# A change to a kernel

A Trainium2 kernel in raw Bass. Each change is traced through the code before it is run; then its result is given, and at the end why.

## The inputs

From the reference program:

~~~python
kernel_name = 'mk_adaln_ffn_d1_seqx_r2_4e4282'
~~~

The reference program's inputs, by name, type and shape:

~~~text
x: float32 [8, 512, 512]
cond_256: float32 [8, 128]
L0_cond_q_right: float32 [4, 128]
L0_cond_spectral_gate: float32 [1, 1, 1, 128]
L0_ffn_gate_w: float32 [8, 512]
L0_ffn_w1: float32 [8, 512, 512]
L0_ffn_w2: float32 [8, 512, 512]
~~~

## The kernel

This version passes the check below. Parts that the changes do not touch are left out, as marked.

~~~python
import numpy as np
from contextlib import ExitStack
import concourse.bass as bass
from concourse import mybir
FP32 = mybir.dt.float32
F32R = mybir.dt.float32r
FP16 = mybir.dt.float16
U32 = mybir.dt.uint32
I32 = mybir.dt.int32
ALU = mybir.AluOpType
ACT = mybir.ActivationFunctionType
AX = mybir.AxisListType
P = 128
B, T_SEQ, D = 8, 512, 512
N = B * T_SEQ
NT = N // P
E, F = 8, 512
CAP = N // E
C4 = D // P
F4 = F // P
S4 = CAP // P
LAST = E - 1
TG = 512
NG = N // TG
TPG = TG // P
# ... lines 26 to 33 stand in the diff
ZW = 3 * E
UNASSIGNED = 16.0
SPARE = CAP
NEPS = 1e-8
THRESHOLD = 0.9
KEY_ULP = 2.0 ** -23
ABOVE = 2.0 ** -24 * (1 + 2.0 ** -20)
G8, G9 = 2.0 ** -8, 2.0 ** -9
WIDTH, WIDTH1 = 0.25, 0.125
BINS = ([(0.0, 0.0 - G9)] + [(31 * k * G8, 31 * k * G8 - G9) for k in range(1, 8)]
        + [(1.25, 1.5 - G9), (447 * G8, 447 * G8 - G9), (2.25, 682 * G8), (745 * G8, 745 * G8 - G9), (3.375, 3.75 - G9),
# ... lines 45 to 51 stand in the diff
NL = TL * E
def table(*columns):
    spans, at = {}, 0
    for name, width in columns:
        spans[name] = (at, at + width)
# ... lines 57 to 66 stand in the diff
NQ = QS + 32
SA = [[1, -1, -1, -1], [1, 1, -1, 1], [1, 1, 1, -1], [1, -1, 1, 1]]
SB = [[1, 1, 1, 1], [-1, 1, -1, 1], [-1, 1, 1, -1], [-1, -1, 1, 1]]
def build(nc, xt_d, x_d, small_d, w1_d, w2_d, cf_d, cg_d, ca_d, ch_d, out_d):
    probs_d = nc.dram_tensor("probs_scratch", (N * ZW, 1), FP32, kind="Internal").ap()
    ctx = ExitStack()
    with ctx:
        ctx.enter_context(nc.allow_low_precision(reason="counts up to 256 are exact in float16"))
        def sb(name, shape, dt=FP32):
            return ctx.enter_context(nc.sbuf_tensor(name, shape, dt))
        def sem(name):
            return ctx.enter_context(nc.semaphore(name))
        cf = sb("cf", [P, NCF])
        cg = sb("cg", [P, NCG])
        ca = sb("ca", [P, NCA], FP16)
        ch = sb("ch", [P, NCH], FP16)
        small = sb("small", [P, NQ])
        cfv = lambda k: cf[:, CF[k][0]:CF[k][1]]
        cgv = lambda k: cg[:, CG[k][0]:CG[k][1]]
        cav = lambda k: ca[:, CA[k][0]:CA[k][1]]
        chv = lambda k: ch[:, CH[k][0]:CH[k][1]]
# ... lines 88 to 95 left out
        region = sb("region", [P, XRING * C4 * TG])
        xt = region[:, :].rearrange("p (r c n) -> p r c n", r=XRING, c=C4 // 2)
        probs = sb("probs", [P, NT, ZW])
        key = sb("key", [P, NT, E])
        cent = sb("cent", [P, 2, TPG * 2, E])
        key16 = sb("key16", [P, TPG * 2, E], FP16)
        rmax = sb("rmax", [P, 2, TPG * 2])
# ... lines 103 to 120 stand in the diff
        incl = sb("incl", [P, E, 2, NT], FP16)
        rows = sb("rows", [P, E, 2, NR], FP16)
        begin = sb("begin", [P, E, 2])
        after = [sb(f"after{i}", [P, 2, CAP], FP16) for i in range(2)]
        before_slot = sb("before_slot", [P, S4, NT], FP16)
# ... lines 126 to 141 left out
        hf = sb("hf", [P, 2, CAP])
# ... lines 143 to 145 left out
        ysb = sb("ysb", [P, S4, D])
        warm = sb("warm", [P, 1])
        ahead = xg[0][:, 0, :].bitcast(FP16)[:, 0:2 * TPG * 2 * E * (E - 1)].rearrange("p (b t e k) -> p b t e k", b=2, e=E, k=E - 1)
        mass = xg[0][:, 1, 0:TPG * 2 * E * (E - 1)].rearrange("p (t e k) -> p t e k", e=E, k=E - 1)
        lev = [sb("lev", [P, TPG * 2, NL], FP16)[:, :, :],
               xg[0][:, 2:4, :].rearrange("p s d -> p (s d)").bitcast(FP16)[:, 0:TPG * 2 * NL].rearrange("p (t l) -> p t l", l=NL)]
        parts = hf[:, :, 0:2 * P]
        diag = ysb[:, :, :].rearrange("p s d -> p (s d)").rearrange("p (q c) -> p q c", c=P)
        bank = [ctx.enter_context(nc.psum_tensor(f"bank{i}", [P, 512], FP32)) for i in range(8)]
        xbank, hbank, ybank = [bank[i] for i in (0, 1, 7, 0)], bank[2:4], bank[4:6]
        vbank = bank[6][:, 0:S4 * NR].rearrange("p (s r) -> p s r", r=NR)
        x0bank = lambda s, js: bank[5 if js.start else (0, 1, 4, 5)[s]][:, :].rearrange("p (c n) -> p c n", c=C4)
        pbank, lbank, rbank, nbank = bank[1:3], [bank[0], bank[3]], bank[4:6], bank[7]
        fbank, kbank, cbank, obank, dbank = [bank[i] for i in (0, 3, 4, 5)], bank[6], bank[1:3], bank[3], bank[7]
        HALF = CAP // 2
# ... lines 161 to 168 stand in the diff
        w2_in = sem("w2_in")
        out_base, probs_out = sem("out_base"), sem("probs_out")
        squares, roots = sem("squares"), sem("roots")
        rot_ready, diag_ready, fold_mm = sem("rot_ready"), sem("diag_ready"), sem("fold_mm")
        gate_folded, parts_mm, parts_ev, logits_mm = sem("gate_folded"), sem("parts_mm"), sem("parts_ev"), sem("logits_mm")
        dve_step, blank_ready = sem("dve_step"), sem("blank_ready")
# ... lines 175 to 181 stand in the diff
            sem(n) for n in ("incl_ready", "off_mm", "rows_mm", "rows_ready", "begin_ready"))
        after_ready, v_mm, gath_ready, slots_ready = (sem(n) for n in ("after_ready", "v_mm", "gath_ready", "slots_ready"))
        xg_in = [[sem(f"xg_in{b}{i}") for i in range(S4)] for b in range(2)]
        score_in = [sem(f"score_in{i}") for i in range(2)]
        xt_mm, x_hi, x_lo = sem("xt_mm"), sem("x_hi"), sem("x_lo")
        w1_term, w1_rot, w1_hi, w1_lo = sem("w1_term"), sem("w1_rot"), sem("w1_hi"), sem("w1_lo")
        w2_hi, w2_lo = sem("w2_hi"), sem("w2_lo")
        h_mm, h_act, h_hi, h_lo = sem("h_mm"), sem("h_act"), sem("h_hi"), sem("h_lo")
        y_mm, y_ev = sem("y_mm"), sem("y_ev")
        added = [sem(f"added{i}") for i in range(S4)]
# ... lines 192 to 237 left out
        def _(pool):
# ... lines 239 to 255 left out
            def scatter(e, s):
# ... lines 257 to 260 left out
                pool.indirect_dma_start(out_d, bass.IndirectOffsetOnAxis(scat[:, e, s:s + 1], 0), ysb[:, s, :], None,
                                        compute_op=ALU.add if e < LAST else ALU.bypass).then_inc(added[s], 16)
            def gather_sums():
                pool.wait_ge(xt_mm, X0 + C4 * (LAST - 1))
                for k in range(S4):
                    pool.wait_ge(added[k], 16 * LAST)
                for s in range(S4):
                    pool.indirect_dma_start(xg[E % 2][:, s, :], None, out_d,
                                            bass.IndirectOffsetOnAxis(scat[:, LAST, s:s + 1], 0)).then_inc(xg_in[E % 2][s], 16)
            gather_x(0)
            gather_x(1)
            pool.wait_ge(probs_out, 16)
            gather_scores(0)
            for e in range(E):
# ... lines 275 to 285 left out
        def _(act):
# ... lines 287 to 293 left out
            def w1_high(e, j):
                act.wait_ge(w1_rot, C4 * e + j + 1)
                if e >= 2:
                    act.wait_ge(h_mm, F4 * (e - 1))
                nc.scalar.activation(w1h[e % 2][:, j, :], w1rot[:, j, :], ACT.Copy).then_inc(w1_hi, 1)
            def w2_high(e):
                act.wait_ge(w2_in, 16 * (e + 1))
                if e >= 2:
                    act.wait_ge(y_mm, S4 * (e - 1))
                nc.scalar.activation(w2h[e % 2][:, :, :], w2raw[:, :, :], ACT.Copy).then_inc(w2_hi, 1)
# ... lines 304 to 330 left out
            def diagonal(j):
# ... lines 332 to 336 left out
                last.then_inc(diag_ready, 1)
            def part_out(c):
# ... lines 339 to 341 left out
                nc.scalar.activation(parts[:, c % 2, :], pbank[c % 2][:, 0:2 * P], ACT.Copy).then_inc(parts_ev, 1)
# ... lines 343 to 345 left out
            def w1_folded(j):
                act.wait_ge(fold_mm, j + 1)
# ... lines 348 to 399 stand in the diff
                    w1_high(1, 1)
# ... lines 401 to 412 stand in the diff
                    continue
                if more:
                    w1_high(e + 1, 1)
                    w1_first(e + 1, 2)
                hidden(e, 3)
                if more:
                    x_high(e + 1, 0)
# ... lines 420 to 429 stand in the diff
                    if e + 2 < E:
                        w1_first(e + 2, 0)
                    y_out(e, 3)
        @block.vector
        def _(dve):
            steps = [0]
            def then(ins):
                steps[0] += 1
                ins.then_inc(dve_step, 1)
                dve.wait_ge(dve_step, steps[0])
            def rotate_w1(e, j):
                dst = w1rot[:, j, :]
                dve.wait_ge(w1_term, C4 * (e - 1) + j + 1)
                for i in range(1, C4):
                    ins = nc.vector.scalar_tensor_tensor(dst, w1raw[:, e % 2, i, :], rot[:, j, i:i + 1], dst,
# ... lines 445 to 456 left out
            def x_low(e, j):
                dve.wait_ge(x_hi, X0 + C4 * (e - 1) + j + 1)
                nc.vector.tensor_tensor(xl[:, j, :], xbank[j][:, :], xh[:, j, :].bitcast(FP32),
                                        ALU.subtract).then_inc(x_lo, 1)
            def x_low0(s):
                for done, js in zip(X0_DONE[s], X0_PARTS[s]):
                    dve.wait_ge(x_hi, done)
                    last = nc.vector.tensor_tensor(xl[:, js, s * P:(s + 1) * P], x0bank(s, js)[:, js],
                                                   xh[:, js, s * P:(s + 1) * P].bitcast(FP32), ALU.subtract)
                last.then_inc(x_lo, 1)
            def h_low(e, f):
                n = F4 * e + f
                dve.wait_ge(h_hi, n + 1)
                nc.vector.tensor_tensor(tiled(hl, e, f), paired(hf[:, n % 2, :], e), tiled(hh, e, f).bitcast(FP32),
                                        ALU.subtract).then_inc(h_lo, 1)
            def slots_after(e):
                if e < 2:
# ... lines 474 to 480 stand in the diff
                    for m in range(2):
                        last = nc.vector.tensor_scalar(after[e % 2][:, m, cs], chv("iota")[:, cs], first[:, m:m + 1], None, ALU.is_ge)
                    last.then_inc(after_ready, 1)
            def rows_of_slots(e, s0, s1):
# ... lines 485 to 487 left out
                nc.vector.tensor_tensor(gath[:, e, s0:s1], tabg[:, s0:s1], vbank[:, s0:s1, NT], ALU.add).then_inc(gath_ready, 1)
            def slot_tables(e):
                dve.wait_ge(v_mm, e + 2)
                rows_of_slots(e, *((S4 // 2, S4) if e == 0 else (0, S4)))
                then(nc.vector.tensor_tensor(tabf[:, :], tabg[:, :], vbank[:, :, NT], ALU.add))
                then(nc.vector.tensor_scalar(tabg[:, :], tabf[:, :], float(N - 1), None, ALU.min))
                nc.vector.tensor_scalar(pidx[:, e, :], tabg[:, :], float(ZW), float(e), ALU.mult, ALU.add)
                then(nc.vector.scalar_tensor_tensor(tabx[:, :], tabf[:, :], float(N), cgv("slot"), ALU.is_ge, ALU.mult))
                nc.vector.tensor_tensor(scat[:, e, :], tabf[:, :], tabx[:, :], ALU.add).then_inc(slots_ready, 1)
            def count_tokens(e0, e1, edges=tb):
                w = e1 - e0
                flat = lambda x: x[:, e0:e1].rearrange("p e m t -> p (e m t)")
                for m, op in enumerate((ALU.is_lt, ALU.is_equal)):
                    ins = nc.vector.tensor_tensor(mask[:, e0:e1, m, :], key[:, :, e0:e1].rearrange("p t e -> p e t"),
                                                  edges[:, e0:e1].unsqueeze(2).to_broadcast([P, w, NT]), op)
                then(ins)
                nc.vector.tensor_tensor_scan(flat(incl), seg[:, 0:w * 2 * NT], flat(mask), 0.0, ALU.mult,
                                             ALU.add).then_inc(incl_ready, 1)
# ... lines 506 to 541 left out
            def assign(c):
# ... lines 543 to 557 left out
                nc.vector.tensor_scalar(left[:, :, :], csum[:, :, :], THRESHOLD, UNASSIGNED, ALU.is_ge,
                                        ALU.mult).then_inc(prob_ready, 1)
                dve.wait_ge(prob_ready, c + 1)
            def order_keys(c):
# ... lines 562 to 568 left out
                if c >= 2:
                    dve.wait_ge(lev_mm, c - 1)
            def key_levels(c, h):
                ts = slice(h * TPG, (h + 1) * TPG)
                nc.vector.tensor_tensor(lev[c % 2][:, ts].rearrange("p t (l e) -> p t l e", e=E),
                                        cav("levels").rearrange("p (l e) -> p l e", e=E).unsqueeze(1).to_broadcast([P, TPG, TL, E]),
                                        key16[:, ts, :].unsqueeze(2).to_broadcast([P, TPG, TL, E]), ALU.is_gt).then_inc(lev_ready, 1)
            def close_keys(c):
                sl = slice(*CHUNKS[c])
                nc.vector.tensor_tensor(key[:, sl], key[:, sl], left[:, :, :], ALU.max).then_inc(key_ready, 1)
                dve.wait_ge(key_ready, c + 1)
            centre(0)
            for c in range(len(CHUNKS)):
                assign(c)
                order_keys(c)
                key_levels(c, 0)
                if c + 1 < len(CHUNKS):
                    centre(c + 1)
# ... lines 587 to 682 stand in the diff
                if more:
                    rotate_w1(e + 1, 3)
                    x_low(e + 1, 2)
# ... lines 686 to 691 stand in the diff
                if s == 0:
                    dve.wait_ge(score_in[LAST % 2], 16 * S4 * (LAST // 2 + 1))
                dve.wait_ge(added[s], 16 * LAST)
                dve.wait_ge(xg_in[E % 2][s], 16 * (E // 2 + 1))
                nc.vector.scalar_tensor_tensor(ysb[:, s, :], ybank[n % 2][:, :], score[:, LAST % 2, s:s + 1], xg[E % 2][:, s, :],
                                               ALU.mult, ALU.add).then_inc(y_ev, 1)
# ... lines 698 to 700 left out
        def _(pe):
            ident = cfv("ident")
# ... lines 703 to 709 stand in the diff
                    if e == 0 and s % 2 == 0:
                        pe.wait_ge(after_ready, 1 + s // 2)
                    if e == 0 and s == 2:
                        last.then_inc(v_mm, 1)
                        keep_clock(2, cbank[1])
                        pe.wait_ge(gath_ready, 1)
                    for m in range(2):
                        last = nc.tensor.matmul(vbank[:, s, :], after[e % 2][:, m, s * P:(s + 1) * P], rows[:, e, m, :],
                                                start=(m == 0), stop=(m == 1))
                last.then_inc(v_mm, 1)
            def transpose_x(e, chunks):
                for s in range(S4):
                    pe.wait_ge(xg_in[e % 2][s], 16 * (e // 2 + 1))
                for j in chunks:
                    if j == 0:
# ... lines 725 to 730 stand in the diff
                        last = nc.tensor.transpose(xbank[j][:, s * P:(s + 1) * P], xg[e % 2][:, s, j * P:(j + 1) * P], ident)
                    last.then_inc(xt_mm, 1)
            def transpose_x0(s):
                pe.wait_ge(xg_in[0][s], 16)
                for js in X0_PARTS[s]:
                    for j in range(C4)[js]:
                        last = nc.tensor.transpose(x0bank(s, js)[:, j, :], xg[0][:, s, j * P:(j + 1) * P], ident)
                    last.then_inc(xt_mm, 1)
            def keep_clock(n, spare, blank=None):
                at, row = (cav("ones"), chv("iota")) if blank is None else (blank[:, 0:P], blank)
                for _ in range(n):
                    nc.tensor.matmul(spare[:, :], at, row, start=True, stop=True)
# ... lines 743 to 746 left out
            def layer1(e, f):
                if f == 0:
                    pe.wait_ge(w1_lo, C4 * (e + 1))
# ... lines 750 to 759 left out
                for j in range(C4):
                    if f == 0:
                        pe.wait_ge(x_lo, C4 * e + j + 1)
                    last = nc.tensor.matmul(dst, w1h[e % 2][:, j, fs], xl[:, j, :], start=False, stop=(j == C4 - 1))
# ... lines 764 to 771 stand in the diff
                if n >= 2:
                    pe.wait_ge(h_act, n - 1)
                ns = slice(HALF * (n // 2), HALF * (n // 2 + 1))
                for i in range(2):
                    f = 2 * (n % 2) + i
# ... lines 777 to 782 stand in the diff
                        nc.tensor.matmul(dst, w1l[0][:, j, fs], xh[:, j, ns], start=False, stop=False)
                    if n % 2 == 0 and i == 0:
                        pe.wait_ge(x_lo, S4 // 2 * (1 + n // 2))
                    for j in range(C4):
                        last = nc.tensor.matmul(dst, w1h[0][:, j, fs], xl[:, j, ns], start=False, stop=(j == C4 - 1))
                last.then_inc(h_mm, 1)
# ... lines 789 to 823 left out
            def count_ahead(c):
                pe.wait_ge(ahead_ready, c + 1)
                for k in range(E - 1):
                    last = nc.tensor.matmul(rbank[c % 2][:, 0:TPG * 2 * E], cav("same"), ahead[:, c % 2, :, :, k],
                                            start=(k == 0), stop=(k == E - 2))
                last.then_inc(rank_mm, 1)
# ... lines 830 to 841 left out
            def folds(q0, q1):
                for q in range(q0, q1):
                    fold(q // C4, q % C4)
# ... lines 845 to 848 left out
            for c in range(len(CHUNKS)):
# ... lines 850 to 862 left out
                if c == 2:
# ... lines 864 to 894 stand in the diff
                starts_out = starts_of(n, e0, e1)
# ... lines 896 to 915 stand in the diff
            keep_clock(1, cbank[1])
            for e in range(E):
                if e == 0:
# ... lines 919 to 936 stand in the diff
                if e == 0:
                    layer2(e, 1)
                if e + 1 < E:
# ... lines 940 to 945 stand in the diff
    cg = np.zeros((P, NCG), np.float32)
    ca = np.zeros((P, NCA), np.float16)
# ... lines 948 to 965 stand in the diff
    ca[:, slice(*CA["levels"])] = np.repeat([at for at, _ in BINS[1:]], E)[None]
    ch[:, slice(*CH["iota"])] = np.arange(CAP)[None]
    above = p[:, None] == p[None] - 1
    corner = (p[:, None] == P - 1) & (p[None] == 0)
    ch[:, slice(*CH["diff"])] = np.eye(P) - above
    ch[:, slice(*CH["shift"])] = above
    ch[:, slice(*CH["nwrap"])] = -1.0 * corner
# ... lines 973 to 979 stand in the diff
    import concourse.bacc as bacc
    from concourse.bass_utils import run_bass_kernel_spmd
    rows = np.concatenate([np.asarray(x).reshape(N, D), np.zeros((P, D), np.float32)])
    xt = np.ascontiguousarray(rows[0:N].reshape(P, NG // 2, 2, TPG, 2, C4 // 2, P).transpose(1, 4, 6, 5, 3, 2, 0))
# ... lines 984 to 987 left out
    signs = np.broadcast_to(np.concatenate([np.ravel(SA), np.ravel(np.transpose(SB))]).astype(np.float32), (P, 32))
    small = np.ascontiguousarray(np.concatenate(
        [cond, right, np.asarray(L0_cond_spectral_gate).reshape(P, 1), cond[:, xor.ravel()], right[:, xor.ravel()], gw, signs],
        axis=1))
    w1 = np.ascontiguousarray(np.asarray(L0_ffn_w1).reshape(E, F, C4, P).transpose(0, 3, 2, 1))
    w2 = np.ascontiguousarray(np.asarray(L0_ffn_w2).reshape(E, D, F4, P).transpose(0, 3, 2, 1))
    cf, cg, ca, ch = shape_constants()
# ... lines 995 to 1003 left out
~~~

## The check

Each version is built for the chip and then run in the instruction-level simulator with its race detector on. The run must end, and the outputs must be finite and agree with the reference within bounds. A version can fail by a data race, a semaphore race, a deadlock, NaN or inf, wrong values, a read of memory that it has not written, or a refusal by the build. The simulator fills memory that was never written with NaN and refuses most reads of bytes that still belong to an earlier tile.

## Change 1, to the kernel above

~~~diff
--- before.py
+++ after.py
@@ -26,8 +26,10 @@
 CHUNKS = ((0, 8), (8, 16), (16, 24), (24, 32))
 GW = 32
 XRING = 4
-KV, KA = 4, 3
-KT = KV + KA
+SETS, SE = 2, E // 2
+KP = 2
+KC = 4
+KT = KP * KC
 ROUNDS = 7
 TC = P // E
 NR = NT + 1
@@ -45,7 +47,7 @@
            (4.375, 1228 * G8), (5.375, 1493 * G8), (6.375, 1755 * G8), (7.375, 2015 * G8), (8.5, 8.5 - WIDTH)])
 TL = len(BINS) - 1
 SPLIT = 1.25
-EARLY = 13 * N // 16
+EARLY = 11 * N // 16
 X0_PARTS = ((slice(0, C4),), (slice(0, 2), slice(2, C4)), (slice(0, C4),), (slice(0, C4),))
 X0_DONE = ((1,), (2, 3), (4,), (5,))
 X0 = X0_DONE[-1][-1]
@@ -57,10 +59,10 @@
         at += width
     return spans, at
 CF, NCF = table(("ident", P))
-CG, NCG = table(("sel", E), ("slot", S4), ("start", KT), ("need", KT), ("step", ROUNDS * KT), ("offset", ROUNDS * KT),
-                ("tops", NL))
+CG, NCG = table(("sel", E), ("slot", S4), ("first", SETS * KC), ("second", SETS * KC), ("need", SETS * KT),
+                ("step", ROUNDS * SETS * KC), ("delta", ROUNDS * SETS * KC), ("tops", TL * SE))
 CA, NCA = table(("same", P), ("ones", P), ("levels", NL))
-CH, NCH = table(("iota", CAP), ("chunks", P), ("lower", P), ("diff", P), ("shift", P), ("nwrap", P), ("wrap", P),
+CH, NCH = table(("iota", CAP), ("chunks", KP * P), ("lower", P), ("diff", P), ("shift", P), ("nwrap", P), ("wrap", P),
                 ("rowbase", 2))
 QA, QB, QG = 13, 29, 45
 QS = QG + E * C4
@@ -103,18 +105,18 @@
         rsum = sb("rsum", [P, 2, TPG * 2])
         csum = sb("csum", [P, TPG * 2, E])
         left = sb("left", [P, TPG * 2, E])
-        below = sb("below", [P, NL])
-        top = sb("top", [P, 1])
-        keys = sb("keys", [P, N // TC])
-        hits = region[:, 0:KT * N // TC // 2].bitcast(FP16).rearrange("p (k n) -> p k n", k=KT)
-        base = sb("base", [P, 2, KT])
-        thr = sb("thr", [P, 2, KT])
-        nxt = sb("nxt", [P, KT])
-        cnt = sb("cnt", [P, 2, KT], FP16)
+        below = sb("below", [P, TL, SE])
+        level_counts = sb("level_counts", [P, NL])
+        top = sb("top", [P, SETS])
+        keys = sb("keys", [P, SETS, N // TC])
+        hits = region[:, S4 * D:S4 * D + KC * N // TC // 2].bitcast(FP16).rearrange("p (k n) -> p k n", k=KC)
+        thr = sb("thr", [P, 2, KC])
+        nxt = sb("nxt", [P, KC])
+        cnt = sb("cnt", [P, 2, KC], FP16)
         passed = sb("passed", [P, KT])
         best = sb("best", [P, 1])
         edge = sb("edge", [P, 2])
-        scale = sb("scale", [P, 3])
+        scale = sb("scale", [P, SETS, 3])
         tb = sb("tb", [P, E])
         mask = sb("mask", [P, E, 2, NT], FP16)
         seg = sb("seg", [P, E * 2 * NT], FP16)
@@ -161,8 +163,16 @@
         halved = lambda a, n: a[:, 2 * (n % 2):2 * (n % 2) + 2, HALF * (n // 2):HALF * (n // 2 + 1)]
         tiled = lambda a, e, n: halved(a, n) if e == 0 else a[:, n, :]
         paired = lambda a, e: a.rearrange("p (f n) -> p f n", f=2) if e == 0 else a
-        starts_of = lambda n, e0, e1: (obank[:, 0:2 * (e1 - e0)] if n == 0 else
-                                       dbank[:, 512 - 2 * (e1 - e0):512]).rearrange("p (e m) -> p e m", m=2)
+        starts_of = lambda n, e0, e1: (obank[:, 0:2 * (e1 - e0)], dbank[:, 504:504 + 2 * (e1 - e0)],
+                                       kbank[:, 192:192 + 2 * (e1 - e0)])[n].rearrange("p (e m) -> p e m", m=2)
+        steps_of = lambda n, w: (dbank, dbank, kbank[:, 256:512])[n][:, 0:2 * w * NT].rearrange("p (e m t) -> p e m t", m=2, t=NT)
+        edges_of = lambda q: kbank[:, 160:160 + SE]
+        set_keys = [kbank[:, 0:N // TC], kbank[:, N // TC:2 * N // TC]]
+        set_counts = lambda q, r: (cbank[r % 2][:, 0:KT] if q == 0 else
+                                   (dbank[:, 400 + KT * (r % 2):400 + KT * (r % 2 + 1)] if r in (0, 1, 4, 5) else
+                                    kbank[:, 176:176 + KT]))
+        first_thr = lambda q, r: cgv("first")[:, KC * q:KC * (q + 1)] if r == 0 else thr[:, r % 2, :]
+        done = lambda q, r: ROUNDS * q + r + 1
         small_in, cf_in, cg_in, ca_in, ch_in = (sem(n) for n in ("small_in", "cf_in", "cg_in", "ca_in", "ch_in"))
         xt_in = [sem(f"xt_in{i}") for i in range(XRING)]
         w1_in = [sem(f"w1_in{i}") for i in range(2)]
@@ -175,7 +185,7 @@
         centred, exped, prob_ready = sem("centred"), sem("exped"), sem("prob_ready")
         ahead_ready, rank_mm = sem("ahead_ready"), sem("rank_mm")
         lev_ready, lev_mm = sem("lev_ready"), sem("lev_mm")
-        key_ready, key_mm = sem("key_ready"), sem("key_mm")
+        key_ready, key_mm, keys_out = sem("key_ready"), sem("key_mm"), sem("keys_out")
         thr_ready, cnt_v, cnt_a, cnt_mm = sem("thr_ready"), sem("cnt_v"), sem("cnt_a"), sem("cnt_mm")
         base_ready, tb_mm = sem("base_ready"), sem("tb_mm")
         incl_ready, off_mm, rows_mm, rows_ready, begin_ready = (
@@ -348,52 +358,70 @@
                 nc.scalar.activation(w1rot[:, j, :], fbank[j][:, :], ACT.Copy).then_inc(w1_rot, 1)
             def rows_out(n, e0, e1):
                 act.wait_ge(rows_mm, n + 1)
-                w = e1 - e0
-                nc.scalar.activation(rows[:, e0:e1, :, 0:NT],
-                                     dbank[:, 0:2 * w * NT].rearrange("p (e m t) -> p e m t", m=2, t=NT),
-                                     ACT.Copy).then_inc(rows_ready, 1)
-                if n == 1:
+                nc.scalar.activation(rows[:, e0:e1, :, 0:NT], steps_of(n, e1 - e0), ACT.Copy).then_inc(rows_ready, 1)
+                if n >= 1:
                     nc.scalar.activation(begin[:, e0:e1], starts_of(n, e0, e1), ACT.Copy).then_inc(begin_ready, 1)
+            def signs(q, r, cols):
+                act.wait_ge(thr_ready, done(q, r))
+                if q + r >= 2:
+                    act.wait_ge(cnt_mm, done(q, r) - 2)
+                for c in cols:
+                    last = nc.scalar.activation(hits[:, c, :], keys[:, q, :], ACT.Sign, bias=first_thr(q, r)[:, c:c + 1],
+                                                accum_out=cnt[:, r % 2, c:c + 1])
+                if cols[-1] == KC - 1:
+                    last.then_inc(cnt_a, 1)
             for c in range(len(CHUNKS)):
                 part_out(c)
                 exp(c)
                 if c < 2:
                     diagonal(2 * c)
                     diagonal(2 * c + 1)
+            act.wait_ge(cg_in, 16)
             for r in range(ROUNDS):
-                act.wait_ge(thr_ready, r + 1)
-                if r >= 2:
-                    act.wait_ge(cnt_mm, r - 1)
-                for k in range(KV, KT):
-                    last = nc.scalar.activation(hits[:, k, :], keys[:, :], ACT.Sign, bias=thr[:, r % 2, k:k + 1],
-                                                accum_out=cnt[:, r % 2, k:k + 1])
-                last.then_inc(cnt_a, 1)
-                if r % 2 == 1:
-                    w1_folded(r // 2)
-                elif r >= 2:
+                signs(0, r, (2, 3))
+                if r == 0:
+                    act.wait_ge(lev_mm, len(CHUNKS))
+                    nc.scalar.activation(level_counts[:, :], nbank[:, 0:NL], ACT.Copy).then_inc(keys_out, 1)
+                elif r == 1:
+                    nc.scalar.activation(keys[:, 1, :], set_keys[1], ACT.Copy).then_inc(keys_out, 1)
+                elif r in (2, 4):
+                    w1_folded(r // 2 - 1)
+                elif r in (3, 5):
                     w1_high(0, r // 2 - 1)
+            signs(1, 0, (0, 1, 2, 3))
+            rows_out(0, 0, 2)
+            w1_folded(2)
+            w1_high(0, 2)
+            w2_high(0)
+            signs(1, 1, (0, 1, 2, 3))
             w1_folded(3)
             w1_high(0, 3)
-            rows_out(0, 0, 2)
-            w2_high(0)
             nc.scalar.activation(warm[:, :], cfv("ident")[:, 0:1], ACT.Gelu)
             x_high0(0)
             x_high0(1)
+            signs(1, 2, (0, 1, 2, 3))
             for e in range(E):
                 more = e + 1 < E
                 hidden(e, 0)
                 if e == 0:
                     x_high0(2)
                     x_high0(3)
-                    rows_out(1, 2, E)
+                    rows_out(1, 2, SE)
                     w1_first(1, 0)
+                if e == 2:
+                    rows_out(2, SE, E)
                 if more:
                     w1_first(e + 1, 1)
+                if e == 1:
+                    signs(1, 5, (0, 1))
                 hidden(e, 1)
                 if more:
                     w1_high(e + 1, 0)
+                if e == 1:
+                    signs(1, 5, (2, 3))
                 hidden(e, 2)
                 if e == 0:
+                    signs(1, 3, (0, 1, 2, 3))
                     hidden(0, 3)
                     x_high(1, 0)
                     x_high(1, 1)
@@ -401,12 +429,14 @@
                     w1_first(1, 2)
                     w1_first(1, 3)
                     y_out(0, 0)
+                    signs(1, 4, (0, 1))
                     w1_high(1, 2)
                     x_high(1, 2)
                     x_high(1, 3)
                     y_out(0, 1)
                     w1_high(1, 3)
                     w2_high(1)
+                    signs(1, 4, (2, 3))
                     y_out(0, 2)
                     w1_first(2, 0)
                     y_out(0, 3)
@@ -420,10 +450,14 @@
                     x_high(e + 1, 1)
                     w1_first(e + 1, 3)
                     w1_high(e + 1, 2)
+                    if e == 1:
+                        signs(1, 6, (0, 1))
                     y_out(e, 0)
                     x_high(e + 1, 2)
                     x_high(e + 1, 3)
                     w1_high(e + 1, 3)
+                    if e == 1:
+                        signs(1, 6, (2, 3))
                     y_out(e, 1)
                     w2_high(e + 1)
                     y_out(e, 2)
@@ -474,7 +508,7 @@
                     dve.wait_ge(off_mm, 1)
                     first = starts_of(0, 0, 2)[:, e]
                 else:
-                    dve.wait_ge(begin_ready, 1)
+                    dve.wait_ge(begin_ready, 1 if e < SE else 2)
                     dve.wait_ge(v_mm, e)
                     first = begin[:, e]
                 for cs in (slice(0, HALF), slice(HALF, CAP)) if e == 0 else (slice(0, CAP),):
@@ -587,96 +621,141 @@
                 key_levels(c, 1)
                 close_keys(c)
                 dve.wait_ge(lev_ready, 2 * (c + 1))
-            table = lambda k, r: cgv(k)[:, r * KT:(r + 1) * KT]
+            def table(k, q, r=0, n=KC):
+                at = n * (r * SETS + q)
+                return cgv(k)[:, at:at + n]
+            def find_top(q, counts):
+                of_set = counts.rearrange("p (l e) -> p l e", e=E)[:, :, SE * q:SE * (q + 1)]
+                then(nc.vector.scalar_tensor_tensor(below[:, :, :], of_set, float(CAP),
+                                                    cgv("tops").rearrange("p (l e) -> p l e", e=SE), ALU.is_lt, ALU.mult,
+                                                    accum_out=top[:, q:q + 1]))
+                then(nc.vector.tensor_scalar(scale[:, q, 0:1], top[:, q:q + 1], SPLIT, -2.0, ALU.is_ge, ALU.add))
+            def scale_keys(q, raw):
+                nc.vector.tensor_scalar(keys[:, q, :], raw, top[:, q:q + 1], scale[:, q, 0:1], ALU.subtract,
+                                        ALU.mult).then_inc(thr_ready, 1)
+            def scale_back(q):
+                nc.vector.tensor_scalar(scale[:, q, 1:2], scale[:, q, 0:1], 3.0, -0.5 if q == 0 else 0.5, ALU.add, ALU.mult)
+                nc.vector.tensor_scalar(scale[:, q, 2:3], scale[:, q, 0:1], 3.0, -0.5 * KEY_ULP, ALU.add, ALU.mult)
+            def count_passed(q, r):
+                dve.wait_ge(cnt_mm, done(q, r))
+                then(nc.vector.scalar_tensor_tensor(passed[:, :], set_counts(q, r), 0.0, table("need", q, 0, KT), ALU.add,
+                                                    ALU.is_ge, accum_out=best[:, :]))
+            def next_thr(q, r):
+                ahead_of = table("second", q) if r == 0 else nxt[:, :]
+                nc.vector.scalar_tensor_tensor(thr[:, (r + 1) % 2, :], table("step", q, r), best[:, :], ahead_of, ALU.mult,
+                                               ALU.add).then_inc(thr_ready, 1)
+                dve.wait_ge(thr_ready, done(q, r + 1))
+            def move_on(q, r):
+                there = nc.vector.tensor_tensor(nxt[:, :], thr[:, (r + 1) % 2, :], table("delta", q, r), ALU.add)
+                if r + 2 == ROUNDS:
+                    then(there)
+                    nc.vector.tensor_scalar(edge[:, 0:1], nxt[:, 0:1], scale[:, q, 1:2], top[:, q:q + 1], ALU.mult, ALU.add)
+            def close_edge(q):
+                nc.vector.scalar_tensor_tensor(edge[:, 1:2], scale[:, q, 2:3], best[:, :], edge[:, 0:1],
+                                               ALU.mult, ALU.add).then_inc(base_ready, 1)
+            def step_set(q, r):
+                count_passed(q, r)
+                if r + 1 < ROUNDS:
+                    next_thr(q, r)
+                    move_on(q, r)
+                else:
+                    close_edge(q)
             dve.wait_ge(cg_in, 16)
-            nc.vector.tensor_copy(base[:, 0, :], cgv("start"))
-            nc.vector.tensor_tensor(thr[:, 0, :], cgv("start"), table("offset", 0), ALU.add)
             dve.wait_ge(lev_mm, len(CHUNKS))
-            then(nc.vector.scalar_tensor_tensor(below[:, :], nbank[:, 0:NL], float(CAP), cgv("tops"), ALU.is_lt, ALU.mult,
-                                                accum_out=top[:, :]))
+            find_top(0, nbank[:, 0:NL])
             dve.wait_ge(key_mm, 1)
-            then(nc.vector.tensor_scalar(scale[:, 0:1], top[:, :], SPLIT, -2.0, ALU.is_ge, ALU.add))
-            nc.vector.tensor_scalar(keys[:, :], kbank[:, 0:N // TC], top[:, 0:1], scale[:, 0:1], ALU.subtract,
-                                    ALU.mult).then_inc(thr_ready, 1)
+            scale_keys(0, set_keys[0])
             dve.wait_ge(thr_ready, 1)
             for r in range(ROUNDS):
-                now, new = r % 2, (r + 1) % 2
                 if r >= 2:
                     dve.wait_ge(cnt_mm, r - 1)
-                for k in range(KV):
-                    last = nc.vector.tensor_scalar(hits[:, k, :], keys[:, :], thr[:, now, k:k + 1], None, ALU.is_ge, ALU.add,
-                                                   accum_out=cnt[:, now, k:k + 1])
+                for c in (0, 1):
+                    last = nc.vector.tensor_scalar(hits[:, c, :], keys[:, 0, :], first_thr(0, r)[:, c:c + 1], None, ALU.is_ge,
+                                                   ALU.add, accum_out=cnt[:, r % 2, c:c + 1])
                 last.then_inc(cnt_v, 1)
                 if r == 0:
-                    nc.vector.tensor_scalar(scale[:, 1:2], scale[:, 0:1], 3.0, -0.5, ALU.add, ALU.mult)
-                    nc.vector.tensor_scalar(scale[:, 2:3], scale[:, 0:1], 3.0, -0.5 * KEY_ULP, ALU.add, ALU.mult)
+                    scale_back(0)
                 else:
-                    then(nc.vector.scalar_tensor_tensor(base[:, now, :], table("step", r - 1), best[:, :], base[:, new, :],
-                                                        ALU.mult, ALU.add))
+                    move_on(0, r - 1)
+                if r == 2:
+                    dve.wait_ge(keys_out, 2)
+                    find_top(1, level_counts[:, :])
+                if r == 4:
+                    scale_back(1)
+                count_passed(0, r)
                 if r + 1 < ROUNDS:
-                    nc.vector.tensor_tensor(nxt[:, :], base[:, now, :], table("offset", r + 1), ALU.add)
+                    next_thr(0, r)
                 else:
-                    nc.vector.tensor_scalar(edge[:, 0:1], base[:, now, 0:1], scale[:, 1:2], top[:, 0:1], ALU.mult, ALU.add)
-                dve.wait_ge(cnt_mm, r + 1)
-                then(nc.vector.scalar_tensor_tensor(passed[:, :], cbank[now][:, 0:KT], 0.0, cgv("need"), ALU.add,
-                                                    ALU.is_ge, accum_out=best[:, :]))
-                if r + 1 < ROUNDS:
-                    nc.vector.scalar_tensor_tensor(thr[:, new, :], table("step", r), best[:, :], nxt[:, :], ALU.mult,
-                                                   ALU.add).then_inc(thr_ready, 1)
-                    dve.wait_ge(thr_ready, r + 2)
-                else:
-                    nc.vector.scalar_tensor_tensor(edge[:, 1:2], scale[:, 2:3], best[:, :], edge[:, 0:1],
-                                                   ALU.mult, ALU.add).then_inc(base_ready, 1)
+                    close_edge(0)
+            scale_keys(1, keys[:, 1, :])
             w1_low(0, 0, 1)
             dve.wait_ge(tb_mm, 1)
             dve.wait_ge(ch_in, 16)
-            count_tokens(0, 2, kbank)
-            nc.vector.tensor_copy(tb[:, :], kbank[:, 0:E])
+            count_tokens(0, 2, edges_of(0))
+            nc.vector.tensor_copy(tb[:, 0:SE], edges_of(0))
             nc.vector.tensor_copy(rows[:, :, :, NT], chv("rowbase").unsqueeze(1).to_broadcast([P, E, 2])).then_inc(rows_ready, 1)
             slots_after(0)
             dve.wait_ge(v_mm, 1)
             rows_of_slots(0, 0, S4 // 2)
             w1_low(0, 1, 2)
             slot_tables(0)
+            step_set(1, 0)
             slots_after(1)
             w1_low(0, 2, 3)
             slot_tables(1)
+            step_set(1, 1)
             w1_low(0, 3, C4)
             x_low0(0)
             x_low0(1)
-            count_tokens(2, E)
+            count_tokens(2, SE)
             w2_low(0)
             for e in range(E):
                 more, later = e + 1 < E, e + 2 < E
                 if e >= 1:
                     w2_low(e)
+                if e == 2:
+                    dve.wait_ge(tb_mm, 2)
+                    nc.vector.tensor_copy(tb[:, SE:E], edges_of(1)).then_inc(dve_step, 1)
+                    steps[0] += 1
+                    dve.wait_ge(dve_step, steps[0])
+                    count_tokens(SE, E)
                 if e >= 1 and more:
                     rotate_w1(e + 1, 0)
-                if e >= 1 and later:
+                if e >= 1 and later and e != 2:
                     slots_after(e + 2)
+                if e == 1:
+                    step_set(1, 4)
                 h_low(e, 0)
                 if e == 0:
                     x_low0(2)
                     x_low0(3)
+                    step_set(1, 2)
                     slots_after(2)
                     rotate_w1(1, 0)
                 elif more:
                     rotate_w1(e + 1, 1)
                 h_low(e, 1)
-                if later:
+                if e == 2:
+                    slots_after(4)
+                elif later:
                     slot_tables(e + 2)
                 if e == 0:
                     rotate_w1(1, 1)
                 h_low(e, 2)
+                if e == 1:
+                    step_set(1, 5)
                 if e == 0:
                     h_low(0, 3)
                     x_low(1, 0)
                     x_low(1, 1)
+                    step_set(1, 3)
                     rotate_w1(1, 2)
                 elif more:
                     rotate_w1(e + 1, 2)
                 if e >= 1:
                     h_low(e, 3)
+                if e == 2:
+                    slot_tables(4)
                 if e >= 1 and more:
                     x_low(e + 1, 0)
                     x_low(e + 1, 1)
@@ -686,6 +765,8 @@
                     x_low(e + 1, 3)
                 if more:
                     w1_low(e + 1, 0, C4)
+                if e == 1:
+                    step_set(1, 6)
             def y_sum(s):
                 n = S4 * LAST + s
                 dve.wait_ge(y_mm, n + 1)
@@ -703,7 +784,7 @@
             def slot_rows(e):
                 if e >= 1:
                     pe.wait_ge(after_ready, e + 2)
-                pe.wait_ge(rows_ready, 2 if e < 2 else 3)
+                pe.wait_ge(rows_ready, 2 + (e + 2) // 4)
                 if e >= 1:
                     pe.wait_ge(slots_ready, e)
                 for s in range(S4):
@@ -725,6 +806,8 @@
                         pe.wait_ge(x_lo, C4 * e)
                     elif j == 2 and e == 1:
                         pe.wait_ge(rows_ready, 3)
+                    elif j == 2 and e == 2:
+                        pe.wait_ge(thr_ready, done(1, 6))
                     elif j == 3:
                         pe.wait_ge(x_lo, C4 * e + 1)
                     for s in range(S4):
@@ -764,8 +847,6 @@
                 last.then_inc(h_mm, 1)
             def layer1_half(n):
                 if n == 0:
-                    pe.wait_ge(w1_lo, C4)
-                if n == 0:
                     pe.wait_ge(x_hi, X0_DONE[1][0])
                 if n == 2:
                     pe.wait_ge(x_hi, X0)
@@ -777,6 +858,8 @@
                     fs = slice(f * P, (f + 1) * P)
                     dst = hbank[n % 2][:, i * HALF:(i + 1) * HALF]
                     for j in range(C4):
+                        if n == 0 and i == 0:
+                            pe.wait_ge(w1_lo, j + 1)
                         if n == 0 and i == 0 and j == 2:
                             pe.wait_ge(x_hi, X0_DONE[1][1])
                         nc.tensor.matmul(dst, w1h[0][:, j, fs], xh[:, j, ns], start=(j == 0), stop=False)
@@ -864,31 +947,41 @@
                     count_ahead(c - 1)
                 logits_by_token(c)
             count_levels(2)
-            keep_clock(7, kbank, blank)
-            count_ahead(3)
+            keep_clock(1, kbank, blank)
             pe.wait_ge(diag_ready, C4)
             pe.wait_ge(w1_in[0], 16)
             pe.wait_ge(centred, len(CHUNKS) - 1)
-            folds(0, 2)
+            folds(0, 1)
+            count_ahead(3)
+            folds(1, 3)
             count_levels(3)
-            def turn_keys(h):
-                pe.wait_ge(key_ready, 2 * (h + 1))
-                return nc.tensor.transpose(kbank[:, h * P:(h + 1) * P],
-                                           key[:, h * TC:(h + 1) * TC, :].rearrange("p t e -> p (t e)"), ident)
+            def turn_keys(q):
+                pe.wait_ge(key_ready, len(CHUNKS))
+                for h in range(2):
+                    of_set = key[:, h * TC:(h + 1) * TC, SE * q:SE * (q + 1)].unsqueeze(2).to_broadcast([P, TC, KP, SE])
+                    last = nc.tensor.transpose(set_keys[q][:, h * P:(h + 1) * P], of_set, ident)
+                last.then_inc(key_mm, 1)
+            def count_keys(q, r):
+                if q == 0:
+                    pe.wait_ge(cnt_v, r + 1)
+                pe.wait_ge(cnt_a, done(q, r))
+                for k in range(KP):
+                    last = nc.tensor.matmul(set_counts(q, r)[:, k * KC:(k + 1) * KC], chv("chunks")[:, k * P:(k + 1) * P],
+                                            cnt[:, r % 2, :], start=True, stop=True)
+                last.then_inc(cnt_mm, 1)
+            def spread_edge(q):
+                pe.wait_ge(base_ready, q + 1)
+                nc.tensor.matmul(edges_of(q), edge[:, 1:2].to_broadcast([P, P]), cgv("sel")[:, 0:SE],
+                                 start=True, stop=True).then_inc(tb_mm, 1)
             turn_keys(0)
-            turn_keys(1).then_inc(key_mm, 1)
+            turn_keys(1)
             pe.wait_ge(ch_in, 16)
             for r in range(ROUNDS):
-                folds(2 + 2 * r, 4 + 2 * r)
-                pe.wait_ge(cnt_v, r + 1)
-                pe.wait_ge(cnt_a, r + 1)
-                nc.tensor.matmul(cbank[r % 2][:, 0:KT], chv("chunks"), cnt[:, r % 2, :],
-                                 start=True, stop=True).then_inc(cnt_mm, 1)
+                folds(3 if r == 0 else 4 + r, 5 + r)
+                count_keys(0, r)
             keep_clock(2, nbank)
-            pe.wait_ge(base_ready, 1)
-            nc.tensor.matmul(kbank[:, 0:E], edge[:, 1:2].to_broadcast([P, P]), cgv("sel"),
-                             start=True, stop=True).then_inc(tb_mm, 1)
-            keep_clock(4, nbank)
+            spread_edge(0)
+            folds(11, 12)
             def count_before(n, e0, e1):
                 pe.wait_ge(incl_ready, n + 1)
                 w = e1 - e0
@@ -896,20 +989,22 @@
                 ends = incl[:, e0:e1, :, NT - 1]
                 nc.tensor.matmul(starts_out, chv("lower"), ends, start=True, stop=False)
                 nc.tensor.matmul(starts_out[:, :, 1], cav("ones"), ends[:, :, 0], start=False, stop=True).then_inc(off_mm, 1)
-                steps_out = dbank[:, 0:2 * w * NT].rearrange("p (e m t) -> p e m t", m=2, t=NT)
+                steps_out = steps_of(n, w)
                 ends = incl[:, e0:e1, :, NT - 1:NT].to_broadcast([P, w, 2, NT])
                 nc.tensor.matmul(steps_out, chv("diff"), incl[:, e0:e1], start=True, stop=False)
                 nc.tensor.matmul(steps_out, chv("shift"), ends, start=False, stop=False)
                 nc.tensor.matmul(steps_out[:, :, 1, :], chv("nwrap"), incl[:, e0:e1, 0, :], start=False, stop=False)
                 nc.tensor.matmul(steps_out[:, :, 1, :], chv("wrap"), ends[:, :, 0, :],
                                  start=False, stop=True).then_inc(rows_mm, 1)
-            pe.wait_ge(w1_rot, C4)
             count_before(0, 0, 2)
             keep_clock(1, cbank[1])
             slot_rows(0)
-            keep_clock(9, cbank[1])
+            pe.wait_ge(rows_ready, 2)
+            count_keys(1, 0)
+            folds(12, 16)
             slot_rows(1)
-            keep_clock(5, cbank[1])
+            count_keys(1, 1)
+            keep_clock(2, cbank[1])
             transpose_x0(0)
             keep_clock(3, cbank[1])
             transpose_x0(1)
@@ -919,18 +1014,28 @@
                     layer1_half(0)
                     transpose_x0(2)
                     transpose_x0(3)
-                    count_before(1, 2, E)
+                    count_before(1, 2, SE)
+                    count_keys(1, 2)
                     layer1_half(1)
                     layer1_half(2)
                     slot_rows(2)
                     layer1_half(3)
+                    count_keys(1, 3)
                 else:
                     layer1(e, 0)
+                    if e == 1:
+                        count_keys(1, 4)
+                    if e == 2:
+                        count_before(2, SE, E)
                     layer1(e, 1)
-                    if e + 2 < E:
+                    if e + 2 < E and e != 2:
                         slot_rows(e + 2)
                     layer1(e, 2)
                     layer1(e, 3)
+                    if e == 1:
+                        count_keys(1, 5)
+                    if e == 2:
+                        slot_rows(4)
                 if e + 1 < E:
                     transpose_x(e + 1, (0, 1))
                 layer2(e, 0)
@@ -940,6 +1045,10 @@
                     transpose_x(e + 1, (2, 3))
                 for s in range(2 if e == 0 else 1, S4):
                     layer2(e, s)
+                    if e == 1 and s == 2:
+                        count_keys(1, 6)
+                    if e == 1 and s == 3:
+                        spread_edge(1)
 def shape_constants():
     p = np.arange(P)
     cf = np.zeros((P, NCF), np.float32)
@@ -948,18 +1057,24 @@
     ch = np.zeros((P, NCH), np.float16)
     cf[:, slice(*CF["ident"])] = np.eye(P)
     cg[:, slice(*CG["sel"])] = p[:, None] == np.arange(E)[None]
-    k = np.arange(KT)
-    act = k >= KV
-    sign = np.where(act, -1.0, 1.0)
     lead = WIDTH1 - G9
     tops = np.array([o + WIDTH1 - lead if at < SPLIT else o + WIDTH - 2 * lead for at, o in BINS])
-    cg[:, slice(*CG["start"])] = -2 * lead * sign
-    cg[:, slice(*CG["need"])] = np.where(act, 2.0 * CAP - N, CAP)
-    for r in range(ROUNDS):
-        step = WIDTH * float(KT + 1) ** -(r + 1)
-        cg[:, CG["step"][0] + r * KT:CG["step"][0] + (r + 1) * KT] = sign * step
-        cg[:, CG["offset"][0] + r * KT:CG["offset"][0] + (r + 1) * KT] = sign * ((k + 1) * step - act * KEY_ULP / 2)
-    cg[:, slice(*CG["tops"])] = np.repeat(np.diff(tops), E)[None] * (np.arange(NL)[None] % E == p[:, None] % E)
+    column = np.arange(KC)
+    taker = np.stack([column >= KC // 2, column >= 0])
+    sign = np.where(taker, -1.0, 1.0)
+    member, part = p % SE, p % KT // SE
+    rank = column[None, :] * KP + part[:, None] + 1
+    step = [WIDTH * float(KT) ** -(r + 1) for r in range(ROUNDS)]
+    offset = np.stack([sign * (rank[:, None, :] * w - taker * KEY_ULP / 2) for w in step], axis=1)
+    start = np.broadcast_to(-2 * lead * sign, (P, SETS, KC))
+    need = np.where(np.tile(taker, (1, KP)), 2.0 * CAP - N, CAP)
+    cg[:, slice(*CG["first"])] = (start + offset[:, 0]).reshape(P, -1)
+    cg[:, slice(*CG["second"])] = (start + offset[:, 1]).reshape(P, -1)
+    cg[:, slice(*CG["need"])] = need.reshape(1, -1)
+    cg[:, slice(*CG["step"])] = np.broadcast_to(np.stack([sign * w for w in step]).reshape(1, -1), (P, ROUNDS * SETS * KC))
+    delta = np.concatenate([offset[:, 2:] - offset[:, 1:-1], -offset[:, -1:], offset[:, 0:1]], axis=1)
+    cg[:, slice(*CG["delta"])] = delta.reshape(P, -1)
+    cg[:, slice(*CG["tops"])] = np.repeat(np.diff(tops), SE)[None] * (np.arange(SE * TL)[None] % SE == member[:, None])
     cg[:, slice(*CG["slot"])] = p[:, None] + np.arange(S4)[None] * P
     ca[:, slice(*CA["same"])] = np.eye(P)
     ca[:, slice(*CA["ones"])] = 1
@@ -973,7 +1088,8 @@
     ch[:, slice(*CH["wrap"])] = corner
     ch[:, CH["rowbase"][0]] = NT * (p > 0)
     ch[:, CH["rowbase"][0] + 1] = np.where(p > 0, NT, -NT * (P - 1))
-    ch[:, slice(*CH["chunks"])] = p[:, None] % E == p[None] % E
+    same = member[:, None] == member[None]
+    ch[:, slice(*CH["chunks"])] = np.concatenate([same & (part == i)[:, None] for i in range(KP)], axis=1)
     ch[:, slice(*CH["lower"])] = p[:, None] < p[None]
     return cf, cg, ca, ch
 def kernel(x, cond_256, L0_cond_q_right, L0_cond_spectral_gate, L0_ffn_gate_w, L0_ffn_w1, L0_ffn_w2):
~~~

### Trace

1. The diff, hunk by hunk.
- Constants: two key sets (`SETS=2`, `SE=4`), `KP=2`, `KC=4`, `KT=8`. `EARLY` is lowered.
- Tables: `first`, `second`, `delta`, and a wider `chunks`.
- Buffers: `top`, `keys`, `scale` are split by set, and `below` holds one set. `level_counts` is new. `hits` moves to `region[:, 2048:2560]`. `base` goes.
- PSUM views: `steps_of`, `starts_of`, `edges_of`, `set_keys`, `set_counts` on banks 1, 2, 3, 6, 7.
- Semaphores: `keys_out` is new, and `done(q,r)=7q+r+1`.
- ACT: `signs`, three `rows_out`, and `w1_folded(2)`, `w1_folded(3)` moved later.
- DVE: `step_set` is spread over experts 0 and 1, and a third `count_tokens` comes at e=2.
- PE: `count_keys`, `spread_edge`, reordered folds. `pe.wait_ge(w1_rot, C4)` is removed, and w1_lo waits become per j.
- Host tables are rebuilt.

2. Do the `thr_ready` counts match? `scale_keys(0)` gives 1 and six `next_thr(0,r)` give 7. `scale_keys(1)` gives 8 = done(1,0), and six more give 14 = done(1,6). `signs(1,0)` waits 8 and `signs(1,6)` waits 14. `cnt_a` rises once per full round, only where `cols[-1] == KC - 1`, so split rounds count once. `cnt_mm` reaches 14. These agree.

3. Shapes. `keys[:, q, :]` has 256 columns, and `set_keys` takes kbank 0:256 and 256:512. `of_set` is 16*2*4 = 128 columns. `set_counts` is 8 wide, written as two closed groups of 4. `starts_of(2)` is kbank 192:200 and `steps_of(2,4)` is 256:512 (2*4*32=256). `starts_of(1)` is dbank 504:508. All fit, and every group closes before the next group in its bank begins.

4. Can ACT and DVE read bank 7 together at `level_counts`? ACT first runs `signs(0,0)`, which waits thr_ready 1. That increment follows `find_top(0, nbank...)` on DVE, so the reads are ordered. For `set_keys[1]`, ACT at r=1 has waited thr_ready 2, which follows cnt_mm 1. That matmul is behind `turn_keys(1)` on PE, and matmuls complete in order. DVE waits `keys_out` 2 before `find_top(1, ...)`, and `spread_edge(0)` overwrites bank 6 only after base_ready. No gap there.

5. `slot_rows(4)` waits rows_ready 2+(6//4)=3, yet needs `rows_out(2)`, the fourth increment. It also waits after_ready 6, from `slots_after(4)`, which waits begin_ready 2. That comes from the ACT instruction behind the rows copy, on a strict FIFO. The missing count is covered.

6. Is there a cycle at e=1/e=2? DVE `step_set(1,6)` needs PE `count_keys(1,6)` after `layer2(1,2)`. That needs ACT `signs(1,6,(2,3))`, which needs thr_ready 14 from `step_set(1,5)`, and `w1_high(2,3)`, whose rotation DVE issues earlier. `spread_edge(1)` then gives tb_mm 2, DVE counts, PE `count_before(2)` follows `layer1(2,0)`, and ACT `rows_out(2)` follows `hidden(2,0)`. No cycle appears in the printed lines.

7. The removed `pe.wait_ge(w1_rot, C4)`. Formerly PE could not go past it until ACT had copied all four `fbank` banks. `fbank` is banks 0, 3, 4, 5. Which reads are now late?
- `w1_folded(0)` (bank 0) and `w1_folded(1)` (bank 3) run at r=2 and r=4, before cnt_a 7, hence before `count_before(0)` writes obank (bank 3). Covered.
- `w1_folded(2)` (bank 4) precedes `signs(1,1)`, whose cnt_a 9 PE awaits in `count_keys(1,1)`. Covered.
- `w1_folded(3)` (bank 5) comes after `signs(1,1, (0, 1, 2, 3))` on ACT. cnt_a 9 says nothing about it.

8. The next PE write to bank 5. After `count_keys(1, 1)` PE runs `keep_clock(2, cbank[1])` (bank 2), `transpose_x0(0)` (bank 0), `keep_clock(3, cbank[1])`, `transpose_x0(1)`. `X0_PARTS[1]` is slice(0,2), slice(2,4). For the second, `bank[5 if js.start else ...]` picks bank 5, and j=2,3 write columns 256:512. `w1_folded(3)` reads `fbank[3][:, :]`, all 512 columns of bank 5.

9. Does another wait order them? `transpose_x0` has only `pe.wait_ge(xg_in[0][s], 16)`, a gather on the Pool queue for expert 0, already possible after the slot tables. `slot_rows(1)` waits after_ready, rows_ready and slots_ready, none of them behind `w1_folded(3)`. `keep_clock` has no wait in its printed body. The first wait that implies `w1_rot` 4 is `pe.wait_ge(w1_lo, j + 1)` at j=3 (or x_hi) in `layer1_half(0)`, after the transposes. So the ACT read of bank 5 and the PE write to the same bytes are unordered. Plain time does not close it: PE's clock-keeping matmuls only pad and order nothing. The Trainium skill's PSUM page says such a pair on one bank and quadrant is a collision that hardware does not arbitrate.

10. Do folds themselves meet bank 5 safely? `folds(12, 16)` writes it after `count_ahead(3)`'s result (`rbank[1]`) was used before key_ready 4, which `turn_keys` awaits. Closed.

11. Bank 6 in expert 0. `count_keys(1, 3)` writes kbank 176:184 after `layer1_half(3)`. DVE reads vbank (bank 6, columns 0:132) in `slot_tables(2)`. PE waits cnt_a 11, meaning ACT `signs(1,3)`, whose thr_ready 11 comes from `step_set(1,2)`, before `slot_tables(2)`. No printed wait puts `slot_tables(2)` first, so this is a second possible bank conflict, with disjoint bytes.

12. `hits` in `region` at 2048:2560 now lives until expert 1. What else besides `xt` overlays `region` is in left-out lines, so nothing is concluded from it.

13. Numerics: eight thresholds per round divide the interval by 8 (`KT` powers), `need` follows the column type, and `delta` row 5 is -offset[6], returning `nxt` to the base before `edge`. Set 1's signs use +0.5 and -offset consistently. No fault found.

14. Weighing: semaphore totals, shapes and deadlock chains hold. The missing order between `w1_folded(3)` and `transpose_x0(1)` on bank 5 exists on every schedule and comes first, ahead of the bank 6 overlap. The forecast is a data race report on PSUM bank 5.

Verdict before the run: it fails with a data race (chance of passing: 17 in 100).

### Result

The version was refused by the build.

~~~text
AssertionError: matmul: the stationary operand (lhsT) lowers to [[256, 128], [8, 16], [0, 2], [1, 4]], which must be a [K, M] pattern with exactly one free dimension (got 4 dims including the partition dim); slice or rearrange lhsT so its free dims merge (the compiler back end: "RHS AP can only have one free dimension")
  line 1117, in kernel: build(nc, *aps, out)
  line 781, in build: @block.tensor
  line 976, in _: turn_keys(0)
  line 962, in turn_keys: last = nc.tensor.transpose(set_keys[q][:, h * P:(h + 1) * P], of_set, ident)
~~~

## Trying a fix

The build refuses `turn_keys(0)`: the stationary operand lowers to partition pair [256, 128] and free pairs [8, 16], [0, 2], [1, 4]. They are 16 tokens, `KP` = 2 repeats and `SE` = 4 experts of `of_set`; step 0 and skipped experts cannot merge into the one allowed free dimension. The former slice was 128 contiguous values. The new `of_set` line set this off; step 3 missed it. Both sets need the same values packed. Each needs 32*2*4 = 256 columns, exactly `keys[:, q, :]`, which is idle until its transposes finish, so Vector can pack there without new memory. The other printed stationary operands changed here are plain slices. Steps 7 to 9 hold separately: `w1_folded(3)` needs ordering before `transpose_x0(1)` writes bank 5, so `w1_rot` is awaited there.

~~~diff
--- before.py
+++ after.py
@@ -661,4 +661,8 @@
                 else:
                     close_edge(q)
+            for q in range(SETS):
+                last = nc.vector.tensor_copy(keys[:, q, :].rearrange("p (t i e) -> p t i e", i=KP, e=SE),
+                                             key[:, :, SE * q:SE * (q + 1)].unsqueeze(2).to_broadcast([P, NT, KP, SE]))
+            last.then_inc(key_ready, 1)
             dve.wait_ge(cg_in, 16)
             dve.wait_ge(lev_mm, len(CHUNKS))
@@ -957,8 +961,7 @@
             count_levels(3)
             def turn_keys(q):
-                pe.wait_ge(key_ready, len(CHUNKS))
+                pe.wait_ge(key_ready, len(CHUNKS) + 1)
                 for h in range(2):
-                    of_set = key[:, h * TC:(h + 1) * TC, SE * q:SE * (q + 1)].unsqueeze(2).to_broadcast([P, TC, KP, SE])
-                    last = nc.tensor.transpose(set_keys[q][:, h * P:(h + 1) * P], of_set, ident)
+                    last = nc.tensor.transpose(set_keys[q][:, h * P:(h + 1) * P], keys[:, q, h * P:(h + 1) * P], ident)
                 last.then_inc(key_mm, 1)
             def count_keys(q, r):
@@ -1008,4 +1011,5 @@
             transpose_x0(0)
             keep_clock(3, cbank[1])
+            pe.wait_ge(w1_rot, C4)
             transpose_x0(1)
             keep_clock(1, cbank[1])
~~~

Each transpose now reads 128 contiguous columns in the same order. `key_ready` reaches 5 after both copies. `key_mm` 1 guards the overwrite of set 0, and `thr_ready` 2 follows the transposes of set 1. The `w1_rot` wait needs, of PE's own work, only instructions already issued, so it adds no cycle. The broadcast copy has three free dimensions, as other Vector operands do. Left-out uses of `region`, and the disjoint accesses in bank 6, remain the main risks. Chance of passing: 66 in 100.

The patched version failed with a data race.

~~~text
PsumBankConflict: PSUM bank conflict (core 0): DVE READ(bank6) and the earlier PE WRITE(bank6) both use PSUM bank 6, partitions 0-31, and nothing orders them: the earlier instruction is PE instruction #157 and engine DVE is only synchronized with PE instructions through #155. Two engines may not access one 2048-byte PSUM bank within the same 32-partition quadrant at the same time, reads included and whether or not their bytes overlap (here partitions 0-127 on PE and 0-127 on DVE): the bank is one single-ported RAM per partition and the hardware does not arbitrate. On trn2 the NEFF runs to completion and NRT reports TRAINIUM_NC_ERROR_TYPE_PSUM_COLLISION (NRT_EXEC_COMPLETED_WITH_ERR, code 1004), a colliding read can return corrupted data and a colliding Activation or DVE write is mostly dropped; measured for every pairing of a PE write, an Activation read or write and a DVE read or write in one block, clean across quadrants and across banks. Order the two with a semaphore wait, or put them on different banks. (neuron-cc's scheduler fences such pairs, in a pass concourse does not run; T
~~~

### A second try, on top of the first

The first fault is gone: the build accepts the packed operand. A fault that it hid now shows. The message is cut and names no line. It names a Vector read of bank 6 against Tensor write #157, with Vector synchronized through #155. That gap of two fits `scale_keys(0, set_keys[0])`: `key_mm` 1 covers the two transposes of `turn_keys(0)`, while the two of `turn_keys(1)` write columns 256:512 of the same `kbank`. The change split the keys into two sets but kept the wait at 1, and disjoint columns do not separate accesses within a bank. The read needs `key_mm` 2. The same slip stands in step 11: `count_keys(1, 3)` writes bank 6 while `slot_tables(2)` may read `vbank`. Its closing `slots_ready` 3 follows those reads, so Tensor waits for it there.

~~~diff
--- before.py
+++ after.py
@@ -668,5 +668,5 @@
             dve.wait_ge(lev_mm, len(CHUNKS))
             find_top(0, nbank[:, 0:NL])
-            dve.wait_ge(key_mm, 1)
+            dve.wait_ge(key_mm, 2)
             scale_keys(0, set_keys[0])
             dve.wait_ge(thr_ready, 1)
@@ -1025,4 +1025,5 @@
                     slot_rows(2)
                     layer1_half(3)
+                    pe.wait_ge(slots_ready, 3)
                     count_keys(1, 3)
                 else:
~~~

`key_mm` reaches 2 without anything from `scale_keys(0)`, since both turns wait only on `key_ready` 5. `slots_ready` 3 needs `v_mm` 4 from `slot_rows(2)`, which Tensor issues before `layer1_half(3)`, and `h_low(0, 1)`, fed by an earlier half. Neither wait closes a cycle. The other printed reads of banks 6 and 7 by set 1 have an ordering wait. A conflict through left-out lines, a `region` overlay or a wrong value remains possible. Chance of passing: 73 in 100.

The patched version passed the check.

The run confirms both patches together: the operand builds, and the bank conflict is gone. It was not run on a chip. No run tested the `w1_rot` and `slots_ready` waits alone, so neither is proven needed. The patch cures the faults and keeps the two-set search. It gives up the overlap of `scale_keys(0, set_keys[0])` with `turn_keys(1)` and the removal of the `w1_rot` wait, and adds two Vector copies before `turn_keys(0)`.

## Why change 1 failed

The message states the rule: the stationary operand of a matmul must be a [K, M] pattern with exactly one free dimension. A right product of counts does not help when the steps cannot merge. Before the change, `.rearrange("p t e -> p (t e)")` over all eight experts merged into one run of 16 × 8 = 128. The build refuses the failing version, so no program exists for it and nothing reaches a chip.

The second message gives the other rule: two engines may not use one PSUM bank in the same quadrant unordered, reads and disjoint bytes included. Before the change the only `key_mm` increment came from `turn_keys(1).then_inc(key_mm, 1)`, after all the key transposes. A wait for 1 therefore covered every transpose into `kbank`; with an increment for each set it no longer did.

The trace in hindsight. Step 3 went wrong. It recorded "`of_set` is 16*2*4 = 128 columns" and closed with "All fit", taking a right element count for a legal operand. The slice of four experts out of eight and the step-0 copy were both printed.

Step 4 is also false in "No gap there". It checked `set_keys[1]` against ACT, but not VectorE's read of `set_keys[0]` against the transposes of set 1, which follow at once on PE in the same bank. The first try's run stopped at a conflict that fits this pair.

Step 14 named bank 5 for the forecast, but the build stopped first. Its claim that shapes hold repeats the error of step 3. Its claim that the bank 5 pair comes first is false too: the unordered read of `set_keys[0]` comes earlier. The races of steps 7 to 9 and 11 follow from the printed waits, as long as the left-out lines, the body of `gather_x` among them, add no order; no run showed either. The patched version orders both, with `pe.wait_ge(w1_rot, C4)` before `transpose_x0(1)` and `pe.wait_ge(slots_ready, 3)` before `count_keys(1, 3)`.

To carry over. When a change slices or broadcasts the data operand of a PE transpose or matmul, write out its [step, count] pairs and check that the stationary operand's free dims merge into one; a matching element count is not enough. When it splits one completion count into several, check each reader of the shared PSUM bank against the writes that its wait no longer covers.
